# A change to a kernel

A Trainium2 kernel in raw Bass for eight cores. Each change is traced through the code before it is run; then its result is given, and at the end why.

## The inputs

From the reference program:

~~~python
kernel_name = 'mk_sandwich_d1_jaxref_1024_6cc695'
def setup_inputs(seed: int = 0):
    np.random.seed(seed)
    _w = jnp.asarray
    def _L0_attn_setup():
        import jax, jax.numpy as jnp
        import numpy as np
        D_MODEL = 1024
        N_HEADS = 16
        D_HEAD = D_MODEL // N_HEADS
        EPS = 1e-06
        def _phi(x):
            return jax.nn.elu(x) + 1.0
        key = jax.random.key(seed)
        k1, k2, k3 = jax.random.split(key, 3)
        x = jax.random.normal(k1, (4, 4096, D_MODEL), dtype=jnp.float32)
        s = 1.0 / np.sqrt(D_MODEL)
        w_qkv = jax.random.uniform(k2, (3 * D_MODEL, D_MODEL), minval=-s, maxval=s, dtype=jnp.float32)
        w_out = jax.random.uniform(k3, (D_MODEL, D_MODEL), minval=-s, maxval=s, dtype=jnp.float32)
        return {'x': x, 'w_qkv': w_qkv, 'w_out': w_out}
    _L0_attn_in = _L0_attn_setup()
    def _L0_ffn_setup():
        import math
        import jax, jax.numpy as jnp
        import numpy as np
        B, T, D = (4, 4096, 1024)
        H = 16
        HD = D // H
        CAP = int(4096 * 0.125)
        DFF = int(D * 4 * 2 / 3)
        EPS = 1e-06
        def rmsnorm(x, g):
            return x * jax.lax.rsqrt(jnp.mean(x * x, axis=-1, keepdims=True) + EPS) * g
        key = jax.random.key(seed)
        ks = jax.random.split(key, 9)
        s = lambda k, shape: jax.random.normal(k, shape, jnp.float32) * 0.02
        return {'x': jax.random.normal(ks[0], (B, T, D), jnp.float32), 'w_router': s(ks[1], (D,)), 'W_qkv': s(ks[2], (3 * D, D)), 'W_out': s(ks[3], (D, D)), 'g1': jnp.ones((D,), jnp.float32), 'g2': jnp.ones((D,), jnp.float32), 'W1': s(ks[4], (DFF, D)), 'W2': s(ks[5], (DFF, D)), 'W3': s(ks[6], (D, DFF))}
    _L0_ffn_in = _L0_ffn_setup()
    _d = {
        "L0_attn_x": _L0_attn_in["x"],
        "L0_attn_w_qkv": _L0_attn_in["w_qkv"],
        "L0_attn_w_out": _L0_attn_in["w_out"],
        "L0_ffn_w_router": _L0_ffn_in["w_router"],
        "L0_ffn_W_qkv": _L0_ffn_in["W_qkv"],
        "L0_ffn_W_out": _L0_ffn_in["W_out"],
        "L0_ffn_g1": _L0_ffn_in["g1"],
        "L0_ffn_g2": _L0_ffn_in["g2"],
        "L0_ffn_W1": _L0_ffn_in["W1"],
        "L0_ffn_W2": _L0_ffn_in["W2"],
        "L0_ffn_W3": _L0_ffn_in["W3"],
    }
    _x0 = _d["L0_attn_x"]
    _d["L0_attn_x"] = jax.random.normal(jax.random.fold_in(jax.random.key(seed), 1), (16, 2048, 1024), dtype=_x0.dtype)
    del _x0
    return _d
~~~

## The kernel

This version passes the check below. Parts that the changes do not touch are left out, as marked.

~~~python
import contextlib
import numpy as np
import ml_dtypes
import concourse.bass as bass
import concourse.mybir as mybir
from concourse.bass_utils import run_bass_kernel_spmd
from concourse.bass_core_rust import IndirectOffsetOnAxis
# ... lines 8 to 13 stand in the diff
D = 1024
L = 2048
T = 16
DFF = 2730
NFFC = 22
NB = 2
NTI = NB * T
EPS_LN = 1e-5
EPS_RMS = 1e-6
# ... lines 23 to 36 stand in the diff
        return []
# ... lines 38 to 65 left out
    kind, blk, p = key
# ... lines 67 to 106 left out
def build_program():
    nc = bass.Bass("TRN2", target_bir_lowering=False)
    x_in = nc.dram_tensor("x_in", [NB, L, D], F32, kind="ExternalInput")
# ... lines 110 to 119 left out
    wr_in = nc.dram_tensor("wr_in", [128, D], F32, kind="ExternalInput")
    g12_in = nc.dram_tensor("g12_in", [128, 16], F32, kind="ExternalInput")
    c_identb = nc.dram_tensor("c_identb", [128, 128], BF16, kind="ExternalInput")
    c_triu = nc.dram_tensor("c_triu", [128, 128], BF16, kind="ExternalInput")
    c_low = nc.dram_tensor("c_low", [128, 128], BF16, kind="ExternalInput")
# ... lines 125 to 143 stand in the diff
        wq = tkt("wq", [128, 8, 8, 128], BF16)
        wk = tkt("wk", [128, 8, 8, 128], BF16)
        wv = tkt("wv", [128, 8, 1024], BF16)
        wo = tkt("wo", [128, 8, 1024], BF16)
        x_sb = tkt("x_sb", [128, 3, 1024], F32)
        xln = tkt("xln", [128, 2, 1024], BF16)
        xT = tkt("xT", [128, 2, 8, 512], BF16)
        qT = tkt("qT", [128, 2, 8, 512], BF16)
        kT = tkt("kT", [128, 2, 8, 512], BF16)
        vv = tkt("vv", [128, 8, 16, 65], BF16)
        kk = tkt("kk", [128, 2, 1024], BF16)
# ... lines 155 to 163 stand in the diff
        S_sb = tkt("S_sb", [128, 8, 130], BF16)
# ... lines 165 to 171 stand in the diff
        rs2 = tkt("rs2", [128, NTI], F32)
        rs4 = tkt("rs4", [128, NTI], F32)
# ... lines 174 to 193 stand in the diff
        rl2 = sbt("rl2", [128, 8], F32)
        rr2 = sbt("rr2", [128, 8], F32)
        nmx = sbt("nmx", [128, 2, 4, 2, 8], F32)
# ... lines 197 to 200 left out
        mvp = sbt("mvp", [128, 8, 2], F32)
        rlp = sbt("rlp", [128, 8], F32)
        rrp = sbt("rrp", [128, 8], F32)
        offp = sbt("offp", [128, 8], F32)
        xs = sbt("xs", [128, 2, 4, 1024], BF16)
# ... lines 206 to 210 left out
        def slt(name, shape, dt):
            return sel.enter_context(nc.sbuf_tensor(name, shape, dt))
        fwq = slt("fwq_sb", [128, 8, 8, 128], BF16)
# ... lines 214 to 227 stand in the diff
            return ffn.enter_context(nc.sbuf_tensor(name, shape, dt))
        w12 = fft("w12_sb", [128, W12_SLOTS, 8, 128], BF16)
        w3 = fft("w3_sb", [128, NFFC, 1024], BF16)
# ... lines 231 to 249 stand in the diff
        ld_w12 = [sem(f"ld_w12{i}") for i in range(W12_SLOTS)]
        st_sel = [sem(f"st_sel{i}") for i in range(2)]
        v_init = sem("v_init")
        v_mv1, a_rs1, v_xln, p_xt, a_xt = sem("v_mv1"), sem("a_rs1"), sem("v_xln"), sem("p_xt"), sem("a_xt")
        p_qk, a_exp, g_min, v_phi = sem("p_qk"), sem("a_exp"), sem("g_min"), sem("v_phi")
        p_v, a_v, p_kt, a_kk = sem("p_v"), sem("a_v"), sem("p_kt"), sem("a_kk")
        p_at, v_mask, p_o, v_norm = sem("p_at"), sem("v_mask"), sem("p_o"), sem("v_norm")
        p_kv, a_S, p_ot, a_ot = sem("p_kv"), sem("a_S"), sem("p_ot"), sem("a_ot")
        p_wo, a_ao, v_mv2, a_rs2 = sem("p_wo"), sem("a_ao"), sem("v_mv2"), sem("a_rs2")
# ... lines 259 to 265 stand in the diff
        p_sc, a_pt, p_pv, v_fnorm = sem("p_sc"), sem("a_pt"), sem("p_pv"), sem("v_fnorm")
        p_fo, a_fo, p_op, v_op = sem("p_fo"), sem("a_fo"), sem("p_op"), sem("v_op")
        a_rr2, v_hn2, p_h2, v_h2 = sem("a_rr2"), sem("v_hn2"), sem("p_h2"), sem("v_h2")
        p_ffa, a_sil, p_ffg, v_act = sem("p_ffa"), sem("a_sil"), sem("p_ffg"), sem("v_act")
        p_w3, v_xp, v_mvp, a_rrp, v_fin = sem("p_w3"), sem("v_xp"), sem("v_mvp"), sem("a_rrp"), sem("v_fin")
        pa_ctx = contextlib.ExitStack()
        pd = [pa_ctx.enter_context(nc.psum_tensor(f"pd{i}", [128, 512], F32)) for i in range(3)]
        pat = pa_ctx.enter_context(nc.psum_tensor("pat", [128, 2, 512], F32))
        po = pa_ctx.enter_context(nc.psum_tensor("po", [128, 512], F32))
# ... lines 275 to 278 left out
        sc = [ps_ctx.enter_context(nc.psum_tensor(f"sc{i}", [128, 2, 512], F32)) for i in range(2)]
# ... lines 280 to 286 stand in the diff
        def ring_bank(key):
            return pd[RING_NO[key] % 3]
# ... lines 289 to 303 left out
        def done(e, s):
            e.drain().then_inc(s, 1)
        def slot_uses(i, n):
# ... lines 307 to 318 stand in the diff
            return fd[FRING_NO[key] % 2]
# ... lines 320 to 336 left out
        SLOTS = score_order()
# ... lines 338 to 345 left out
        FFN = ffn_order()
        FFN_NO = {key: n for n, key in enumerate(FFN)}
        h1f = h1T[:].bitcast(F32)
        def xp_rows(m):
            return h1f[:, 0, 4 * (m % 2):4 * (m % 2) + 4, :].rearrange("a k e -> a (k e)")
        def fin_rows(m):
            return h1f[:, 1, 4 * (m % 2):4 * (m % 2) + 4, :].rearrange("a k e -> a (k e)")
        def ff_slot(n):
            return ff[(n + 1) % 4]
        def sync_program(e):
            def load_x(n):
                if n >= 3:
                    e.wait_ge(v_xln, n - 2)
# ... lines 359 to 412 stand in the diff
            for p in range(8):
# ... lines 414 to 419 left out
            for k in range(8):
                e.dma_start(out=wo[:, k, :], in_=awo[k]).then_inc(ld_wo, 16)
            def clamp(key):
                m = phi_no(key)
# ... lines 424 to 440 stand in the diff
            for p in range(8):
# ... lines 442 to 447 left out
            def gather(b):
                e.wait_ge(v_selid, b + 1)
                if b:
# ... lines 451 to 459 stand in the diff
                e.dma_start(out=w12[:, i % W12_SLOTS, :, :], in_=w12_in[i].rearrange("a (k e) -> a k e", k=8)
# ... lines 461 to 478 left out
                load_w12(i)
# ... lines 480 to 488 stand in the diff
                    out=out_rows, out_offset=IndirectOffsetOnAxis(selid[:, n:n + 1], 0),
                    in_=fin_rows(n), in_offset=None,
                    element_offset=(n // 4) * L * D).then_inc(st_sel[n % 2], 16)
        def tensor_program(e):
            def claim(key):
                g = RING_NO[key]
                if g >= 3:
                    s, count = ring_read(RING[g - 3])
                    e.wait_ge(s, count)
# ... lines 498 to 504 stand in the diff
                    r = e.matmul(dst[:, k * 128:(k + 1) * 128], xln[:, n % 2, k * 128:(k + 1) * 128], identb[:],
                                 start=True, stop=True, is_transpose=True)
# ... lines 507 to 555 left out
            def scores(j, rnd):
                blk, t = divmod(j, 4)
                e.wait_ge(v_phi, 16 * (blk + 1))
                if 3 * j + rnd:
                    e.wait_ge(v_mask, 3 * j + rnd)
                for i, p in enumerate(ROUNDS[rnd]):
                    for s in range(2):
                        r = e.matmul(pat[:, s, i * 128:(i + 1) * 128],
                                     kT[64 * s:64 * s + 64, blk % 2, p, t * 128:(t + 1) * 128],
# ... lines 565 to 567 left out
            def attend(j, rnd):
# ... lines 569 to 571 left out
                e.wait_ge(v_mask, 3 * j + rnd + 1)
# ... lines 573 to 591 left out
                for p in pairs:
                    c0 = 65 * (p % 4)
                    for s in range(2):
                        r = e.matmul(pS[p // 4][64 * s:64 * s + 64, c0:c0 + 65],
                                     kk[:, j % 2, p * 128 + 64 * s:p * 128 + 64 * s + 64],
                                     vv[:, slot, 2 * p + s, :], start=(first and p % 4 == 0),
# ... lines 598 to 607 stand in the diff
# ... lines 608 to 619 left out
                for key in g[2:3]:
                    dense(key)
# ... lines 622 to 627 stand in the diff
# ... lines 628 to 636 left out
# ... lines 637 to 643 stand in the diff
                    s, count = f_read(FRING[g - 2])
                    e.wait_ge(s, count)
            def slot_claim(key):
                n = SLOT_NO[key]
                if n >= 2:
                    s, count = slot_read(SLOTS[n - 2])
                    e.wait_ge(s, count)
# ... lines 651 to 866 left out
        def vector_program(e):
            def x_stats(n):
                e.wait_ge(ld_x[n % 3], 16 * slot_uses(n, 3))
                if n:
                    e.wait_ge(v_mv1, n)
# ... lines 872 to 883 stand in the diff
# ... lines 884 to 890 left out
                e.scalar_tensor_tensor(dst[:, blk % 2, p, :], ring_bank(key)[:], 0.0, ee[:, m % 3, :],
                                       ALU.max, ALU.add).then_inc(v_phi, 1)
# ... lines 893 to 900 left out
            def normal(j, rnd):
# ... lines 902 to 911 left out
                e.tensor_tensor(oo[:, j % 2, 128 * pairs[0]:128 * pairs[0] + 64 * nh].rearrange(
                                    "a (h e) -> a h e", e=64),
                                src[:, :, 0:64], bass.AP(den, 0, [[6, 128], [1, nh], [0, 64]]),
                                ALU.mult).then_inc(v_norm, 1)
            def ao_stats(w):
                e.wait_ge(a_ao, 2 * w + 2)
# ... lines 918 to 979 stand in the diff
                if now:
# ... lines 981 to 988 left out
# ... lines 989 to 995 stand in the diff
                if now:
# ... lines 997 to 1049 stand in the diff
                e.tensor_scalar(hn[:, t % 2, :], xs[:, b, t, :], rr1[:, n:n + 1], None, ALU.mult).then_inc(v_hn1, 1)
            def gain(kind, b, t, made, s):
# ... lines 1052 to 1054 left out
                e.tensor_tensor(dst[:, b, :, t * 128:(t + 1) * 128],
                                f_bank16((kind, b, t))[:].rearrange("a (k e) -> a k e", k=8),
                                bass.AP(g12, g0, [[16, 128], [1, 8], [0, 128]]), ALU.mult).then_inc(s, 1)
# ... lines 1058 to 1100 left out
            def last_rows(m):
# ... lines 1102 to 1110 left out
                e.drain()
                for half in range(2):
                    e.bn_stats(bnp[:, 6 * half:6 * half + 6], xp_rows(m)[:, half * 512:half * 512 + 512])
# ... lines 1114 to 1136 stand in the diff
                        gain("h1", b, t - 1, p_h1, v_h1)
                gain("h1", b, 3, p_h1, v_h1)
            for b in range(NB):
# ... lines 1140 to 1165 left out
            second_norm(1, 3)
# ... lines 1167 to 1174 stand in the diff
                e.drain()
# ... lines 1176 to 1182 stand in the diff
# ... lines 1183 to 1201 left out
            def k_copy(j):
# ... lines 1203 to 1205 left out
                e.copy(kk[:, j % 2, :], ring_bank16(("kt", j))[:]).then_inc(a_kk, 1)
            def o_copy(w):
# ... lines 1208 to 1210 left out
# ... lines 1211 to 1219 stand in the diff
                    for s in range(2):
                        e.copy(S_sb[64 * s:64 * s + 64, 4 * m:4 * m + 4, 65 * s:65 * s + 65],
                               pS[m][64 * s:64 * s + 64, 0:260].rearrange("a (p e) -> a p e", e=65)).then_inc(a_S, 1)
            def ao_rstd(z):
                e.wait_ge(v_mv2, z + 1)
# ... lines 1225 to 1237 stand in the diff
                x_spread(n)
            for u in range(NPER):
# ... lines 1240 to 1246 stand in the diff
                for key in g[0:1]:
                    evacuate(key)
                if 0 <= w < NTI:
# ... lines 1250 to 1256 stand in the diff
                for key in g[2:3]:
# ... lines 1258 to 1264 stand in the diff
                if n < NTI:
                    x_spread(n)
                if now:
# ... lines 1268 to 1274 left out
            done(e, token_end)
# ... lines 1276 to 1283 stand in the diff
                e.copy((qfT if kind == "fq" else kfT)[:, b, p, :], f_bank((kind, b, p))[:]).then_inc(a_fqk, 1)
            def fv_copy(b, g):
                t, half = divmod(g, 2)
# ... lines 1287 to 1387 left out
def kernel(L0_attn_x, L0_attn_w_qkv, L0_attn_w_out, L0_ffn_w_router,
# ... lines 1389 to 1401 left out
    consts = dict(
        c_identb=np.eye(128, dtype=np.float32).astype(ml_dtypes.bfloat16),
        c_triu=(rows[:, None] <= rows[None, :]).astype(ml_dtypes.bfloat16),
        c_low=later.T.astype(ml_dtypes.bfloat16),
# ... lines 1406 to 1412 stand in the diff
    def pair_chunks(w):
        n = w.shape[0] // 128
        return np.ascontiguousarray(w.reshape(n, 128, 8, 128).transpose(0, 3, 2, 1)).reshape(n, 128, 1024)
# ... lines 1416 to 1435 left out
        wr_in=np.ascontiguousarray(np.tile(wr[None, :], (128, 1))),
        g12_in=np.ascontiguousarray(np.concatenate(
            [np.asarray(L0_ffn_g1, np.float32).reshape(8, 128).T,
             np.asarray(L0_ffn_g2, np.float32).reshape(8, 128).T], axis=1)),
# ... lines 1440 to 1442 left out
    for core in range(8):
# ... lines 1444 to 1449 left out
~~~

## The check

Each version is built for the chip and then run in the instruction-level simulator with its race detector on. The run must end, and the outputs must be finite and agree with the reference within bounds. A version can fail by a data race, a semaphore race, a deadlock, NaN or inf, wrong values, a read of memory that it has not written, or a refusal by the build. The simulator fills memory that was never written with NaN and refuses most reads of bytes that still belong to an earlier tile. The race detector takes semaphore waits and drains, with what follows from them, as order. Queue order serves between TensorE's matmuls and transposes, except in the row-tile case below; on another engine it does not order a compute instruction's write after an earlier compute instruction's read, whatever the distance. It also counts as data races, when nothing orders them, two engines on one PSUM bank and 32-partition quadrant, reads included; two matmuls from different row tiles of one tiling mode into one bank and quadrant; and two Pool instructions in which different Q7 cores both read or both write the same 16 partitions, the cores being counted from each operand's start partition. A wait on an engine's compute instruction covers its earlier compute instructions. Most reads of SBUF or PSUM bytes last written under another tensor's name are refused, padding included.

## Change 1, to the kernel above

~~~diff
--- before.py
+++ after.py
@@ -8,6 +8,7 @@
 F32 = mybir.dt.float32
 BF16 = mybir.dt.bfloat16
 U32 = mybir.dt.uint32
+F16 = mybir.dt.float16
 ALU = mybir.AluOpType
 ACT = mybir.ActivationFunctionType
 AX = mybir.AxisListType
@@ -23,14 +24,16 @@
 EPS_DEN = 1e-6
 NBLK = NTI // 4
 ROUNDS = ((0, 1, 2), (3, 4, 5), (6, 7))
-LAG_J, LAG_W, LAG_Z = 4, 5, 6
-NPER = NTI + LAG_Z
-XW = 1028
+LAG_J, LAG_W, LAG_Z, LAG_Y = 4, 5, 6, 7
+NPER = NTI + LAG_Y
+SW = 5
+M_X, R_3, G_A, S_W = 0, 2, 3, 4
 KOFF = (0, 512, 896, 1152)
 MAXROUNDS = ((0, 1), (2,), (3,))
 EXPROUNDS = ((0,), (1,), (2, 3))
 N_W12 = 2 * NFFC
 W12_SLOTS = 18
+XR = 4
 def dense_of(u):
     blk, t = divmod(u, 4)
     if blk >= NBLK:
@@ -125,19 +128,24 @@
     c_negq = nc.dram_tensor("c_negq", [128, 128], BF16, kind="ExternalInput")
     c_negk = nc.dram_tensor("c_negk", [128, 128], BF16, kind="ExternalInput")
     c_pick = nc.dram_tensor("c_pick", [128, 1024], BF16, kind="ExternalInput")
-    c_iota512 = nc.dram_tensor("c_iota512", [128, 512], F32, kind="ExternalInput")
+    c_identf = nc.dram_tensor("c_identf", [128, 128], F32, kind="ExternalInput")
+    c_iota512 = nc.dram_tensor("c_iota512", [128, 512], F16, kind="ExternalInput")
     c_idpc = nc.dram_tensor("c_idpc", [128, 32], BF16, kind="ExternalInput")
     out = nc.dram_tensor("out", [NB, L, D], F32, kind="ExternalOutput")
-    x1scr = nc.dram_tensor("x1scr", [NB, L, XW], F32)
-    srow_scr = nc.dram_tensor("srow_scr", [NB, 2048], F32)
+    kept_scr = nc.dram_tensor("kept_scr", [NB, 128, T * SW], F32)
     with contextlib.ExitStack() as ctx:
         def sbt(name, shape, dt):
             return ctx.enter_context(nc.sbuf_tensor(name, shape, dt))
         identb = sbt("identb", [128, 128], BF16)
         triu = sbt("triu", [128, 128], BF16)
+        identf = sbt("identf", [128, 128], F32)
+        low = sbt("low", [128, 128], BF16)
         s_pm = sbt("s_pm", [128, 32], F32)
         selid = sbt("selid", [128, 8], U32)
+        keptid = sbt("keptid", [128, 8], U32)
         sumw = sbt("sumw", [128, 1], F32)
+        cnt = sbt("cnt", [128, T, T + 3], F32)
+        rank = sbt("rank", [128, NB, T], F32)
         tok = contextlib.ExitStack()
         def tkt(name, shape, dt):
             return tok.enter_context(nc.sbuf_tensor(name, shape, dt))
@@ -155,9 +163,9 @@
         at_sb = tkt("at_sb", [128, 2, 8, 128], BF16)
         oo = tkt("oo", [128, 2, 1024], BF16)
         oT = tkt("oT", [128, 2, 1024], BF16)
-        ao = tkt("ao", [128, 2, 1024], F32)
-        xr = tkt("xr", [128, 3, XW], F32)
-        yy = tkt("yy", [128, 2, 1024], F32)
+        ao = tkt("ao", [128, 1024], F32)
+        xr = tkt("xr", [128, XR, 1024], F32)
+        sbc = tkt("sbc", [128, 2048], F32)
         ee = tkt("ee", [128, 3, 512], BF16)
         junk_a = tkt("junk_a", [128, 1024], BF16)
         junk_v = tkt("junk_v", [128, 1024], BF16)
@@ -165,7 +173,7 @@
         wrbc = tkt("wrbc", [128, 1024], F32)
         bn6 = tkt("bn6", [128, 2, 12], F32)
         den = tkt("den", [128, 6], F32)
-        mv1 = tkt("mv1", [128, NTI, 2], F32)
+        kept = tkt("kept", [128, NTI, SW], F32)
         mv2 = tkt("mv2", [128, NTI, 2], F32)
         lnv = tkt("lnv", [128, 4, NTI], F32)
         rs1 = tkt("rs1", [128, NTI], F32)
@@ -174,20 +182,22 @@
         ssq = tkt("ssq", [128, NTI], F32)
         dot = tkt("dot", [128, NTI], F32)
         ga = tkt("ga", [128, NTI], F32)
-        ga1 = tkt("ga1", [128, NTI], F32)
+        neg = tkt("neg", [128, NTI], F32)
+        off = tkt("off", [128, NTI], F32)
         gb = tkt("gb", [128, NTI], F32)
         tok.close()
-        low = sbt("low", [128, 128], BF16)
         negq = sbt("negq", [128, 128], BF16)
         negk = sbt("negk", [128, 128], BF16)
         pick = sbt("pick", [128, 8, 128], BF16)
-        iota512 = sbt("iota512", [128, 512], F32)
+        iota512 = sbt("iota512", [128, 512], F16)
         idpc = sbt("idpc", [128, 16, 2], BF16)
         g12 = sbt("g12", [128, 16], F32)
-        cnt = sbt("cnt", [128, 3, 16], F32)
-        rank = sbt("rank", [128, 16], F32)
         selc = sbt("selc", [128, 8], F32)
-        selv = sbt("selv", [128, 4], F32)
+        selv = sbt("selv", [128, 2, 4], F32)
+        back = sbt("back", [128, 8, SW], F32)
+        k1 = sbt("k1", [128, 8], F32)
+        k2 = sbt("k2", [128, 8], F32)
+        k3 = sbt("k3", [128, 8], F32)
         rl = sbt("rl", [128, 8], F32)
         rr1 = sbt("rr1", [128, 8], F32)
         sq2 = sbt("sq2", [128, 8], F32)
@@ -214,14 +224,12 @@
         fwk = slt("fwk_sb", [128, 8, 8, 128], BF16)
         fwv = slt("fwv_sb", [128, 8, 1024], BF16)
         fwo = slt("fwo_sb", [128, 8, 1024], BF16)
-        xg = slt("xg", [128, 4, XW], F32)
+        xg = slt("xg", [128, 4, 1024], F32)
         kfT = slt("kfT", [128, 2, 8, 512], BF16)
         fv = slt("fv", [128, 2, 4, 16, 65], BF16)
         PT = slt("PT", [128, 2, 2, 1280], BF16)
         of = slt("of", [128, 2, 4, 128], BF16)
-        sbc = slt("sbc", [128, 2048], F32)
         oh = slt("oh", [128, 2, 512], BF16)
-        junk_f = slt("junk_f", [128, 2048], BF16)
         sel.close()
         ffn = contextlib.ExitStack()
         def fft(name, shape, dt):
@@ -231,19 +239,18 @@
         act = fft("act", [128, 2, NFFC, 512], BF16)
         sil = fft("sil", [128, 4, 512], BF16)
         ffn.close()
-        xg2 = sbt("xg2", [128, 8, XW], F32)
+        xg2 = sbt("xg2", [128, 8, 1024], F32)
         def sem(name):
             return ctx.enter_context(nc.semaphore(name))
-        ld_const, ld_late = sem("ld_const"), sem("ld_late")
+        ld_ident, ld_const, ld_late = sem("ld_ident"), sem("ld_const"), sem("ld_late")
         ld_wq = [sem(f"ld_wq{p}") for p in range(8)]
         ld_wk = [sem(f"ld_wk{p}") for p in range(8)]
         ld_wv, ld_wo = sem("ld_wv"), sem("ld_wo")
         ld_x = [sem(f"ld_x{i}") for i in range(3)]
-        ld_xr = [sem(f"ld_xr{i}") for i in range(3)]
-        st_out = [sem(f"st_out{i}") for i in range(2)]
-        st_x1 = [sem(f"st_x1{i}") for i in range(3)]
-        st_srow = [sem(f"st_srow{i}") for i in range(2)]
-        ld_srow = sem("ld_srow")
+        ld_xr = [sem(f"ld_xr{i}") for i in range(XR)]
+        st_out = [sem(f"st_out{i}") for i in range(XR)]
+        st_kept = [sem(f"st_kept{i}") for i in range(NB)]
+        ld_back = [sem(f"ld_back{i}") for i in range(4)]
         ld_xg = [sem(f"ld_xg{i}") for i in range(4)]
         ld_xg2 = [sem(f"ld_xg2{i}") for i in range(8)]
         ld_fv, ld_fo, ld_w3 = sem("ld_fv"), sem("ld_fo"), sem("ld_w3")
@@ -259,7 +266,9 @@
         v_x1, a_rs3, v_ssw, a_rs4 = sem("v_x1"), sem("a_rs3"), sem("v_ssw"), sem("a_rs4")
         v_gab, g_y, v_dot, v_score = sem("v_gab"), sem("g_y"), sem("v_dot"), sem("v_score")
         token_end = sem("token_end")
-        v_count, v_hot, p_sel, v_selid = sem("v_count"), sem("v_hot"), sem("p_sel"), sem("v_selid")
+        p_row, v_row = sem("p_row"), sem("v_row")
+        v_hot, p_sel, v_selid = sem("v_hot"), sem("p_sel"), sem("v_selid")
+        v_k2, v_x1g = sem("v_k2"), sem("v_x1g")
         v_finit, a_rr1, v_hn1, p_h1, v_h1 = sem("v_finit"), sem("a_rr1"), sem("v_hn1"), sem("p_h1"), sem("v_h1")
         p_fqk, a_fqk, p_fv, a_fv = sem("p_fqk"), sem("a_fqk"), sem("p_fv"), sem("a_fv")
         p_max, v_max, v_hl, p_nt, a_nt = sem("p_max"), sem("v_max"), sem("v_hl"), sem("p_nt"), sem("a_nt")
@@ -280,7 +289,7 @@
         pv = ps_ctx.enter_context(nc.psum_tensor("pv", [128, 2, 512], F32))
         ps_ctx.close()
         ff = [ctx.enter_context(nc.psum_tensor(f"ff{i}", [128, 2, 512], F32)) for i in range(4)]
-        x1_rows = x1scr.rearrange("b l d -> (b l) d")
+        kept_rows = kept_scr.rearrange("b p (c i) -> (b p c) i", i=SW)
         out_rows = out.rearrange("b l d -> (b l) d")
         RING = ring_order()
         RING_NO = {key: g for g, key in enumerate(RING)}
@@ -307,12 +316,10 @@
             return i // n + 1
         def token_phase_over(e):
             e.wait_ge(token_end, 3)
-            for s in range(2):
-                e.wait_ge(st_out[s], 16 * (NTI // 2))
-            for s in range(3):
-                e.wait_ge(st_x1[s], 16 * slot_uses(NTI - 3 + (s - NTI) % 3, 3))
+            for s in range(XR):
+                e.wait_ge(st_out[s], 16 * (NTI // XR))
             for b in range(NB):
-                e.wait_ge(st_srow[b], 16 * T)
+                e.wait_ge(st_kept[b], 16)
         FRING = select_ring()
         FRING_NO = {key: g for g, key in enumerate(FRING)}
         def f_bank(key):
@@ -359,54 +366,41 @@
                 e.dma_start(out=x_sb[:, n % 3, :],
                             in_=x_in[n // T, (n % T) * 128:(n % T + 1) * 128, :]).then_inc(ld_x[n % 3], 16)
             def load_residual(z):
-                if z >= 3:
-                    e.wait_ge(st_x1[z % 3], 16 * slot_uses(z - 3, 3))
-                    e.wait_ge(g_y, z - 2)
-                e.dma_start(out=xr[:, z % 3, 0:D],
-                            in_=x_in[z // T, (z % T) * 128:(z % T + 1) * 128, :]).then_inc(ld_xr[z % 3], 16)
+                if z >= XR:
+                    e.wait_ge(st_out[z % XR], 16 * slot_uses(z - XR, XR))
+                e.dma_start(out=xr[:, z % XR, :],
+                            in_=x_in[z // T, (z % T) * 128:(z % T + 1) * 128, :]).then_inc(ld_xr[z % XR], 16)
             def store_default(z):
                 e.wait_ge(g_y, z + 1)
                 e.dma_start(out=out[z // T, (z % T) * 128:(z % T + 1) * 128, :],
-                            in_=yy[:, z % 2, :]).then_inc(st_out[z % 2], 16)
-            def store_x1(z):
-                e.wait_ge(v_gab, z + 1)
-                e.wait_ge(a_rs3, z + 1)
-                e.dma_start(out=x1scr[z // T, (z % T) * 128:(z % T + 1) * 128, :],
-                            in_=xr[:, z % 3, :]).then_inc(st_x1[z % 3], 16)
-            def store_score(z):
-                e.wait_ge(v_score, z + 1)
-                e.dma_start(out=bass.AP(srow_scr, z * 128, [[1, 128], [1, 1]]),
-                            in_=s_pm[:, z:z + 1]).then_inc(st_srow[z // T], 16)
+                            in_=xr[:, z % XR, :]).then_inc(st_out[z % XR], 16)
+            def store_kept(b):
+                e.wait_ge(v_score, 16 * b + 16)
+                e.dma_start(out=kept_scr[b], in_=kept[:, 16 * b:16 * b + 16, :].rearrange("a c i -> a (c i)")
+                            ).then_inc(st_kept[b], 16)
             load_x(0)
-            e.dma_start(out=identb[:], in_=c_identb[:, :]).then_inc(ld_const, 16)
+            e.dma_start(out=identb[:], in_=c_identb[:, :]).then_inc(ld_ident, 16)
             load_x(1)
             load_x(2)
-            for dst, src in ((wrbc, wr_in), (triu, c_triu)):
+            for dst, src in ((wrbc, wr_in), (triu, c_triu), (identf, c_identf), (low, c_low)):
                 e.dma_start(out=dst[:], in_=src[:, :]).then_inc(ld_const, 16)
             for n in range(3, 6):
                 load_x(n)
             for u in range(NPER):
-                n, z = u + 4, u - LAG_Z
+                n, z, y = u + 4, u - LAG_Z, u - LAG_Y
                 if n + 2 < NTI:
                     load_x(n + 2)
+                if 0 <= y < NTI:
+                    store_default(y)
                 if 0 <= z + 1 < NTI:
                     load_residual(z + 1)
-                if z >= 1:
-                    store_score(z - 1)
-                    store_default(z - 1)
-                if z >= 0:
-                    store_x1(z)
-            store_score(NTI - 1)
-            store_default(NTI - 1)
+                if y in (T - 1, NTI - 1):
+                    store_kept(y // T)
             token_phase_over(e)
-            for dst, src in ((low, c_low), (negq, c_negq), (negk, c_negk), (iota512, c_iota512), (g12, g12_in)):
+            for dst, src in ((negq, c_negq), (negk, c_negk), (iota512, c_iota512), (g12, g12_in)):
                 e.dma_start(out=dst[:], in_=src[:, :]).then_inc(ld_late, 16)
             e.dma_start(out=idpc[:], in_=c_idpc.rearrange("a (c i) -> a c i", i=2)).then_inc(ld_late, 16)
             e.dma_start(out=pick[:], in_=c_pick.rearrange("a (p k) -> a p k", p=8)).then_inc(ld_late, 16)
-            for b in range(NB):
-                if b:
-                    e.wait_ge(v_count, b)
-                e.dma_start(out=sbc[:], in_=bass.AP(srow_scr, b * 2048, [[0, 128], [1, 2048]])).then_inc(ld_srow, 16)
             for s in range(2):
                 e.wait_ge(st_sel[s], 16 * 4)
         def gpsimd_program(e):
@@ -424,17 +418,15 @@
                 e.wait_ge(a_exp, m + 1)
                 e.tensor_scalar(ee[:, m % 3, :], ee[:, m % 3, :], 1.0, 0.0, ALU.min, ALU.max).then_inc(g_min, 1)
             def default_rows(z):
-                e.wait_ge(v_gab, z + 1)
-                if z >= 2:
-                    e.wait_ge(st_out[z % 2], 16 * slot_uses(z - 2, 2))
-                e.tensor_scalar(yy[:, z % 2, :], xr[:, z % 3, 0:D], ga1[:, z:z + 1], gb[:, z:z + 1],
+                e.wait_ge(v_dot, z + 1)
+                e.tensor_scalar(xr[:, z % XR, :], xr[:, z % XR, :], kept[:, z, G_A:G_A + 1], gb[:, z:z + 1],
                                 ALU.mult, ALU.add).then_inc(g_y, 1)
             for u in range(NPER):
                 z = u - LAG_Z
                 for key in dense_of(u):
                     if key[0] != "v":
                         clamp(key)
-                if z >= 0:
+                if 0 <= z < NTI:
                     default_rows(z)
             done(e, token_end)
             token_phase_over(e)
@@ -451,9 +443,13 @@
                     e.wait_ge(v_hn1, 4 * b)
                 for t in range(4):
                     e.indirect_dma_start(
-                        out=xg[:, t, :], out_offset=None, in_=x1_rows,
+                        out=back[:, 4 * b + t, :], out_offset=None, in_=kept_rows,
+                        in_offset=IndirectOffsetOnAxis(keptid[:, b * 4 + t:b * 4 + t + 1], 0),
+                        element_offset=b * L * SW).then_inc(ld_back[t], 16)
+                    e.indirect_dma_start(
+                        out=xg[:, t, :], out_offset=None, in_=out_rows,
                         in_offset=IndirectOffsetOnAxis(selid[:, b * 4 + t:b * 4 + t + 1], 0),
-                        element_offset=b * L * XW).then_inc(ld_xg[t], 16)
+                        element_offset=b * L * D).then_inc(ld_xg[t], 16)
             def load_w12(i):
                 if i >= W12_SLOTS:
                     e.wait_ge(p_ffg, FFN_NO[((i - W12_SLOTS) // 2, 1)] + 1)
@@ -480,9 +476,11 @@
             e.wait_ge(p_ffg, len(FFN))
             for n in range(8):
                 e.indirect_dma_start(
-                    out=xg2[:, n, :], out_offset=None, in_=x1_rows,
+                    out=xg2[:, n, :], out_offset=None, in_=out_rows,
                     in_offset=IndirectOffsetOnAxis(selid[:, n:n + 1], 0),
-                    element_offset=(n // 4) * L * XW).then_inc(ld_xg2[n], 16)
+                    element_offset=(n // 4) * L * D).then_inc(ld_xg2[n], 16)
+            for n in range(8):
+                e.wait_ge(ld_xg2[n], 16)
             for n in range(8):
                 e.wait_ge(v_fin, n + 1)
                 e.indirect_dma_start(
@@ -498,7 +496,7 @@
             def x_transpose(n):
                 e.wait_ge(v_xln, n + 1)
                 if n == 0:
-                    e.wait_ge(ld_const, 16 * 3)
+                    e.wait_ge(ld_ident, 16)
                 claim(("xt", n))
                 dst = ring_bank16(("xt", n))
                 for k in range(8):
@@ -598,10 +596,18 @@
                                      stop=(p % 4 == 3), skip_group_check=True)
                 if rnd == 2:
                     r.then_inc(p_kv, 1)
+            def score_row(y):
+                e.wait_ge(v_score, y + 1)
+                if y == 0:
+                    e.wait_ge(ld_const, 16 * 4)
+                else:
+                    e.wait_ge(v_row, y)
+                e.matmul(pat[:, 1, 384:512], bass.AP(s_pm, y, [[NTI, 128], [0, 128]]), identf[:],
+                         start=True, stop=True, is_transpose=True).then_inc(p_row, 1)
             for n in range(4):
                 x_transpose(n)
             for u in range(NPER):
-                n, j, w = u + 4, u - LAG_J, u - LAG_W
+                n, j, w, y = u + 4, u - LAG_J, u - LAG_W, u - LAG_Y
                 g = dense_of(u)
                 now = 0 <= j < NTI
                 if now:
@@ -622,6 +628,8 @@
                 if now:
                     attend(j, 1)
                     scores(j, 2)
+                if 0 <= y < NTI:
+                    score_row(y)
                 for key in g[3:4]:
                     dense(key)
                 if 0 <= w < NTI:
@@ -637,7 +645,7 @@
                 for key in g[5:6]:
                     dense(key)
             token_phase_over(e)
-            e.wait_ge(ld_late, 16 * 7)
+            e.wait_ge(ld_late, 16 * 6)
             def f_claim(key):
                 g = FRING_NO[key]
                 if g >= 2:
@@ -872,12 +880,12 @@
                 for c in range(2):
                     e.bn_stats(bn6[:, 0, 6 * c:6 * c + 6], x_sb[:, n % 3, 512 * c:512 * c + 512])
                 e.drain()
-                e.bn_aggr(mv1[:, n, :], bn6[:, 0, :]).then_inc(v_mv1, 1)
+                e.bn_aggr(kept[:, n, M_X:M_X + 2], bn6[:, 0, :]).then_inc(v_mv1, 1)
             def x_normal(n):
                 e.wait_ge(a_rs1, n + 1)
                 if n >= 2:
                     e.wait_ge(p_xt, n - 1)
-                e.tensor_scalar(xln[:, n % 2, :], x_sb[:, n % 3, :], mv1[:, n, 0:1], rs1[:, n:n + 1],
+                e.tensor_scalar(xln[:, n % 2, :], x_sb[:, n % 3, :], kept[:, n, M_X:M_X + 1], rs1[:, n:n + 1],
                                 ALU.subtract, ALU.mult).then_inc(v_xln, 1)
             def phi(key):
                 if key[0] == "v":
@@ -918,62 +926,85 @@
                 if w:
                     e.wait_ge(v_mv2, w)
                 for c in range(2):
-                    e.bn_stats(bn6[:, 1, 6 * c:6 * c + 6], ao[:, w % 2, 512 * c:512 * c + 512])
+                    e.bn_stats(bn6[:, 1, 6 * c:6 * c + 6], ao[:, 512 * c:512 * c + 512])
                 e.drain()
                 e.bn_aggr(mv2[:, w, :], bn6[:, 1, :]).then_inc(v_mv2, 1)
             def residual(z):
-                row = xr[:, z % 3, :]
+                row = xr[:, z % XR, :]
                 e.wait_ge(a_rs2, z + 1)
-                if z >= 3:
-                    e.wait_ge(st_x1[z % 3], 16 * slot_uses(z - 3, 3))
-                e.tensor_tensor(row[:, D + 2:D + 3], mv2[:, z, 0:1], rs2[:, z:z + 1], ALU.mult)
-                e.drain()
-                e.scalar_tensor_tensor(row[:, D:D + 1], mv1[:, z, 0:1], -1.0, row[:, D + 2:D + 3],
+                e.tensor_tensor(off[:, z:z + 1], mv2[:, z, 0:1], rs2[:, z:z + 1], ALU.mult)
+                e.drain()
+                e.scalar_tensor_tensor(neg[:, z:z + 1], kept[:, z, M_X:M_X + 1], -1.0, off[:, z:z + 1],
                                        ALU.mult, ALU.subtract)
-                e.wait_ge(ld_xr[z % 3], 16 * slot_uses(z, 3))
-                e.scalar_tensor_tensor(row[:, 0:D], ao[:, z % 2, :], rs2[:, z:z + 1], row[:, 0:D],
-                                       ALU.mult, ALU.add).then_inc(v_x1, 1)
+                e.wait_ge(ld_xr[z % XR], 16 * slot_uses(z, XR))
+                e.scalar_tensor_tensor(row, ao[:], rs2[:, z:z + 1], row, ALU.mult, ALU.add).then_inc(v_x1, 1)
             def second_var(z):
-                r3 = xr[:, z % 3, D + 1:D + 2]
+                r3 = kept[:, z, R_3:R_3 + 1]
                 e.wait_ge(a_rs3, z + 1)
-                e.scalar_tensor_tensor(xr[:, z % 3, D + 3:D + 4], ssq[:, z:z + 1], r3, r3,
+                e.scalar_tensor_tensor(kept[:, z, S_W:S_W + 1], ssq[:, z:z + 1], r3, r3,
                                        ALU.mult, ALU.mult).then_inc(v_ssw, 1)
             def default_gains(z):
-                row = xr[:, z % 3, :]
                 e.wait_ge(a_rs4, z + 1)
-                e.tensor_tensor(ga[:, z:z + 1], row[:, D + 1:D + 2], rs4[:, z:z + 1], ALU.mult)
-                e.drain()
-                e.tensor_scalar(ga1[:, z:z + 1], ga[:, z:z + 1], 1.0, None, ALU.add)
-                e.scalar_tensor_tensor(gb[:, z:z + 1], ga[:, z:z + 1], row[:, D:D + 1], row[:, D + 2:D + 3],
+                e.tensor_tensor(ga[:, z:z + 1], kept[:, z, R_3:R_3 + 1], rs4[:, z:z + 1], ALU.mult)
+                e.drain()
+                e.tensor_scalar(kept[:, z, G_A:G_A + 1], ga[:, z:z + 1], 1.0, None, ALU.add)
+                e.scalar_tensor_tensor(gb[:, z:z + 1], ga[:, z:z + 1], neg[:, z:z + 1], off[:, z:z + 1],
                                        ALU.mult, ALU.subtract).then_inc(v_gab, 1)
             def score_product(z):
-                e.scalar_tensor_tensor(junk_v[:], xr[:, z % 3, 0:D], 1.0, wrbc[:], ALU.mult, ALU.mult,
+                e.scalar_tensor_tensor(junk_v[:], xr[:, z % XR, :], 1.0, wrbc[:], ALU.mult, ALU.mult,
                                        accum_out=dot[:, z:z + 1]).then_inc(v_dot, 1)
             def score(z):
-                row = xr[:, z % 3, :]
                 e.wait_ge(v_dot, z + 1)
-                e.scalar_tensor_tensor(dot[:, z:z + 1], row[:, D:D + 1], sumw[:], dot[:, z:z + 1],
+                e.scalar_tensor_tensor(dot[:, z:z + 1], neg[:, z:z + 1], sumw[:], dot[:, z:z + 1],
                                        ALU.mult, ALU.add)
                 e.drain()
-                e.tensor_tensor(s_pm[:, z:z + 1], dot[:, z:z + 1], row[:, D + 1:D + 2], ALU.mult).then_inc(v_score, 1)
+                e.tensor_tensor(s_pm[:, z:z + 1], dot[:, z:z + 1], kept[:, z, R_3:R_3 + 1], ALU.mult
+                                ).then_inc(v_score, 1)
+            def row_copy(y):
+                t = y % T
+                e.wait_ge(p_row, y + 1)
+                e.tensor_copy(sbc[:, 128 * t:128 * t + 128], pat[:, 1, 384:512]).then_inc(v_row, 1)
+            def count(y):
+                b, t = divmod(y, T)
+                row = sbc[:, 128 * t:128 * t + 128]
+                s_col = s_pm[:, y:y + 1]
+                e.wait_ge(v_row, y + 1)
+                for c in range(t + 1):
+                    e.tensor_scalar(junk_v[:, 128 * (c % 8):128 * (c % 8) + 128], row, s_pm[:, 16 * b + c:16 * b + c + 1],
+                                    None, ALU.is_gt, ALU.add, accum_out=cnt[:, c, t:t + 1])
+                    if c % 8 == 7:
+                        e.drain()
+                e.drain()
+                e.scalar_tensor_tensor(junk_v[:, 0:128], row, s_col, low[:], ALU.is_equal, ALU.mult,
+                                       accum_out=cnt[:, t, T:T + 1])
+                for half in range(2):
+                    width = min(t - 8 * half, 8) * 128
+                    if width > 0:
+                        e.drain()
+                        e.tensor_scalar(junk_v[:, 0:width], sbc[:, 1024 * half:1024 * half + width], s_col, None,
+                                        ALU.is_ge, ALU.add, accum_out=cnt[:, t, T + 1 + half:T + 2 + half])
+                e.drain()
+                if t == T - 1:
+                    e.tensor_reduce(rank[:, b, :], cnt[:], AX.X, ALU.add)
+                    e.drain()
             e.memset(vv[:, :, :, 64:65], 1.0)
             e.memset(S_sb[:], 0.0)
-            e.memset(xr[:, :, D:XW], 0.0).then_inc(v_init, 1)
+            e.memset(cnt[:], 0.0).then_inc(v_init, 1)
             x_stats(0)
             for n in range(4):
                 x_stats(n + 1)
                 x_normal(n)
                 if n == 0:
-                    e.wait_ge(ld_const, 16 * 3)
+                    e.wait_ge(ld_const, 16 * 4)
                     e.reduce_sum(sumw[:], wrbc[:], AX.X)
                     e.drain()
             for u in range(NPER):
-                n, j, w, z = u + 4, u - LAG_J, u - LAG_W, u - LAG_Z
+                n, j, w, z, y = u + 4, u - LAG_J, u - LAG_W, u - LAG_Z, u - LAG_Y
                 g = dense_of(u)
                 now = 0 <= j < NTI
                 if now:
                     mask(j, 0)
-                if z >= 0:
+                if 0 <= z < NTI:
                     residual(z)
                 for key in g[0:1]:
                     phi(key)
@@ -989,7 +1020,9 @@
                 if now:
                     normal(j, 1)
                     mask(j, 2)
-                if z >= 0:
+                if 0 <= y < NTI:
+                    row_copy(y)
+                if 0 <= z < NTI:
                     second_var(z)
                 for key in g[3:4]:
                     phi(key)
@@ -997,53 +1030,52 @@
                     normal(j, 2)
                 for key in g[4:6]:
                     phi(key)
-                if z >= 0:
+                if 0 <= z < NTI:
                     default_gains(z)
                     score_product(z)
                 if 0 <= w < NTI:
                     ao_stats(w)
-                if z >= 0:
+                if 0 <= z < NTI:
                     score(z)
                 if n + 1 < NTI:
                     x_stats(n + 1)
+                if 0 <= y < NTI:
+                    count(y)
             done(e, token_end)
             token_phase_over(e)
-            def count_above(b):
-                e.wait_ge(ld_srow, 16 * (b + 1))
-                for c in range(16):
-                    s_col = s_pm[:, 16 * b + c:16 * b + c + 1]
-                    if c:
-                        e.tensor_scalar(junk_f[:, 0:128 * c], sbc[:, 0:128 * c], s_col, None, ALU.is_ge, ALU.add,
-                                        accum_out=cnt[:, 0, c:c + 1])
-                    e.tensor_scalar(junk_f[:, 128 * c:2048], sbc[:, 128 * c:2048], s_col, None, ALU.is_gt, ALU.add,
-                                    accum_out=cnt[:, 1, c:c + 1])
-                    e.drain()
-                    e.scalar_tensor_tensor(junk_f[:, 0:128], sbc[:, 128 * c:128 * c + 128], s_col, low[:],
-                                           ALU.is_equal, ALU.mult, accum_out=cnt[:, 2, c:c + 1])
-                    e.drain()
-                e.tensor_tensor(rank[:], cnt[:, 0, :], cnt[:, 1, :], ALU.add)
-                e.drain()
-                e.tensor_tensor(rank[:], rank[:], cnt[:, 2, :], ALU.add).then_inc(v_count, 1)
-                e.drain()
             def one_hot(b):
                 for c in range(16):
                     if 16 * b + c >= 2:
                         e.wait_ge(p_sel, 16 * b + c - 1)
-                    e.tensor_scalar(oh[:, c % 2, :], iota512[:], rank[:, c:c + 1], None, ALU.is_equal
+                    e.tensor_scalar(oh[:, c % 2, :], iota512[:], rank[:, b, c:c + 1], None, ALU.is_equal
                                     ).then_inc(v_hot, 1)
                 e.wait_ge(p_sel, 16 * b + 16)
                 e.tensor_copy(selc[:], pv[:, 0, 0:8])
                 e.drain()
-                e.scalar_tensor_tensor(selv[:], bass.AP(selc, 1, [[8, 128], [2, 4]]), 128.0,
-                                       bass.AP(selc, 0, [[8, 128], [2, 4]]), ALU.mult, ALU.add)
-                e.drain()
-                e.tensor_copy(selid[:, 4 * b:4 * b + 4], selv[:]).then_inc(v_selid, 1)
+                for i in range(2):
+                    e.scalar_tensor_tensor(selv[:, i, :], bass.AP(selc, 1 - i, [[8, 128], [2, 4]]), (128.0, 16.0)[i],
+                                           bass.AP(selc, i, [[8, 128], [2, 4]]), ALU.mult, ALU.add)
+                e.drain()
+                e.tensor_copy(keptid[:, 4 * b:4 * b + 4], selv[:, 1, :])
+                e.tensor_copy(selid[:, 4 * b:4 * b + 4], selv[:, 0, :]).then_inc(v_selid, 1)
+            def undo_gains(b):
+                for t in range(4):
+                    e.wait_ge(ld_back[t], 16 * (b + 1))
+                n = 4 * b
+                e.reciprocal(k2[:, n:n + 4], back[:, n:n + 4, G_A])
+                e.drain()
+                e.tensor_tensor(k1[:, n:n + 4], k2[:, n:n + 4], back[:, n:n + 4, R_3], ALU.mult)
+                e.tensor_tensor(k3[:, n:n + 4], k2[:, n:n + 4], back[:, n:n + 4, M_X], ALU.mult)
+                e.drain()
+                e.tensor_tensor(k3[:, n:n + 4], back[:, n:n + 4, M_X], k3[:, n:n + 4], ALU.subtract
+                                ).then_inc(v_k2, 1)
+                e.drain()
             def first_norm(b, t):
                 n = 4 * b + t
                 e.wait_ge(ld_xg[t], 16 * (b + 1))
                 e.wait_ge(a_rr1, n + 1)
-                e.tensor_scalar(xs[:, b, t, :], xg[:, t, 0:D], xg[:, t, D:D + 1], xg[:, t, D + 1:D + 2],
-                                ALU.add, ALU.mult)
+                e.tensor_scalar(xs[:, b, t, :], xg[:, t, :], back[:, n, M_X:M_X + 1], k1[:, n:n + 1],
+                                ALU.subtract, ALU.mult)
                 e.drain()
                 if n >= 2:
                     e.wait_ge(p_h1, n - 1)
@@ -1114,23 +1146,25 @@
                 e.drain()
                 e.bn_aggr(mvp[:, m, :], bnp[:]).then_inc(v_mvp, 1)
                 e.wait_ge(a_rrp, m + 1)
-                e.wait_ge(ld_xg2[m], 16)
-                e.scalar_tensor_tensor(offp[:, m:m + 1], mvp[:, m, 0:1], rrp[:, m:m + 1], xg2[:, m, D + 2:D + 3],
-                                       ALU.mult, ALU.add)
+                e.tensor_tensor(offp[:, m:m + 1], mvp[:, m, 0:1], rrp[:, m:m + 1], ALU.mult)
                 if m >= 2:
                     e.wait_ge(st_sel[m % 2], 16 * slot_uses(m - 2, 2))
-                e.scalar_tensor_tensor(fin_rows(m), xp_rows(m), rrp[:, m:m + 1], xg2[:, m, 0:D],
+                e.wait_ge(v_x1g, m + 1)
+                e.scalar_tensor_tensor(fin_rows(m), xp_rows(m), rrp[:, m:m + 1], xg2[:, m, :],
                                        ALU.mult, ALU.add)
                 e.drain()
                 e.tensor_scalar(fin_rows(m), fin_rows(m), offp[:, m:m + 1], None,
                                 ALU.subtract).then_inc(v_fin, 1)
+            def residual_again(m):
+                e.wait_ge(ld_xg2[m], 16)
+                e.tensor_scalar(xg2[:, m, :], xg2[:, m, :], k2[:, m:m + 1], k3[:, m:m + 1],
+                                ALU.mult, ALU.add).then_inc(v_x1g, 1)
             e.memset(fv[:, :, :, :, 64:65], 1.0)
-            e.memset(cnt[:, 0, 0:1], 0.0)
             e.memset(hl[:], 0.0).then_inc(v_finit, 1)
-            e.wait_ge(ld_late, 16 * 7)
+            e.wait_ge(ld_late, 16 * 6)
             for b in range(NB):
-                count_above(b)
                 one_hot(b)
+                undo_gains(b)
                 for t in range(4):
                     first_norm(b, t)
                     if t:
@@ -1167,8 +1201,12 @@
             gain("h2", 1, 3, p_h2, v_h2)
             for n in range(len(FFN)):
                 gate(n)
+            residual_again(0)
+            residual_again(1)
             for m in range(8):
                 last_rows(m)
+                if m + 2 < 8:
+                    residual_again(m + 2)
         def scalar_program(e):
             def inv_sqrt(dst, src, tmp, scale, eps, s):
                 e.activation(tmp, src, ACT.Ln, bias=float(eps), scale=scale)
@@ -1176,7 +1214,7 @@
                 e.activation(dst, tmp, ACT.Exp, scale=-0.5).then_inc(s, 1)
             def x_rstd(n):
                 e.wait_ge(v_mv1, n + 1)
-                inv_sqrt(rs1[:, n:n + 1], mv1[:, n, 1:2], lnv[:, 0, n:n + 1], 1.0, EPS_LN, a_rs1)
+                inv_sqrt(rs1[:, n:n + 1], kept[:, n, M_X + 1:M_X + 2], lnv[:, 0, n:n + 1], 1.0, EPS_LN, a_rs1)
             def x_spread(n):
                 e.wait_ge(p_xt, n + 1)
                 blk, t = divmod(n, 4)
@@ -1211,9 +1249,9 @@
                 e.copy(oT[:, w % 2, :], ring_bank16(("ot", w))[:]).then_inc(a_ot, 1)
             def ao_copy(w, half):
                 e.wait_ge(p_wo, 2 * w + half + 1)
-                if w >= 2 and half == 0:
-                    e.wait_ge(v_x1, w - 1)
-                e.copy(ao[:, w % 2, 512 * half:512 * half + 512], ring_bank(("wo", w, half))[:]).then_inc(a_ao, 1)
+                if w and half == 0:
+                    e.wait_ge(v_x1, w)
+                e.copy(ao[:, 512 * half:512 * half + 512], ring_bank(("wo", w, half))[:]).then_inc(a_ao, 1)
             def state_copy(j):
                 e.wait_ge(p_kv, j + 1)
                 for m in range(2):
@@ -1225,13 +1263,13 @@
                 inv_sqrt(rs2[:, z:z + 1], mv2[:, z, 1:2], lnv[:, 1, z:z + 1], 1.0, EPS_LN, a_rs2)
             def x1_square(z):
                 e.wait_ge(v_x1, z + 1)
-                e.activation(junk_a[:], xr[:, z % 3, 0:D], ACT.Square, bias=xr[:, z % 3, D:D + 1],
+                e.activation(junk_a[:], xr[:, z % XR, :], ACT.Square, bias=neg[:, z:z + 1],
                              accum_out=ssq[:, z:z + 1])
                 e.drain()
-                inv_sqrt(xr[:, z % 3, D + 1:D + 2], ssq[:, z:z + 1], lnv[:, 2, z:z + 1], 1.0 / D, EPS_LN, a_rs3)
+                inv_sqrt(kept[:, z, R_3:R_3 + 1], ssq[:, z:z + 1], lnv[:, 2, z:z + 1], 1.0 / D, EPS_LN, a_rs3)
             def second_rstd(z):
                 e.wait_ge(v_ssw, z + 1)
-                inv_sqrt(rs4[:, z:z + 1], xr[:, z % 3, D + 3:D + 4], lnv[:, 3, z:z + 1], 1.0 / D, EPS_LN, a_rs4)
+                inv_sqrt(rs4[:, z:z + 1], kept[:, z, S_W:S_W + 1], lnv[:, 3, z:z + 1], 1.0 / D, EPS_LN, a_rs4)
             e.wait_ge(v_init, 1)
             for n in range(4):
                 x_rstd(n)
@@ -1240,7 +1278,7 @@
                 n, j, w, z = u + 4, u - LAG_J, u - LAG_W, u - LAG_Z
                 g = dense_of(u)
                 now = 0 <= j < NTI
-                if z >= 0:
+                if 0 <= z < NTI:
                     ao_rstd(z)
                 if n < NTI:
                     x_rstd(n)
@@ -1250,7 +1288,7 @@
                     o_copy(w)
                 for key in g[1:2]:
                     evacuate(key)
-                if z >= 0:
+                if 0 <= z < NTI:
                     x1_square(z)
                 if 0 <= w < NTI:
                     ao_copy(w, 0)
@@ -1258,7 +1296,7 @@
                     evacuate(key)
                 for key in g[3:4]:
                     evacuate(key)
-                if z >= 0:
+                if 0 <= z < NTI:
                     second_rstd(z)
                 if 0 <= w < NTI:
                     ao_copy(w, 1)
@@ -1276,8 +1314,8 @@
             token_phase_over(e)
             def first_rstd(b, t):
                 n = 4 * b + t
-                e.wait_ge(ld_xg[t], 16 * (b + 1))
-                inv_sqrt(rr1[:, n:n + 1], xg[:, t, D + 3:D + 4], rl[:, n:n + 1], 1.0 / D, EPS_RMS, a_rr1)
+                e.wait_ge(ld_back[t], 16 * (b + 1))
+                inv_sqrt(rr1[:, n:n + 1], back[:, n, S_W:S_W + 1], rl[:, n:n + 1], 1.0 / D, EPS_RMS, a_rr1)
             def qk_copy(kind, b, p):
                 n = 16 * b + 2 * p + (kind == "fk")
                 e.wait_ge(p_fqk, n + 1)
@@ -1406,7 +1444,8 @@
         c_negq=np.where(later, np.float32(-1e30), np.float32(0)).astype(ml_dtypes.bfloat16),
         c_negk=np.where(later.T, np.float32(-1e30), np.float32(0)).astype(ml_dtypes.bfloat16),
         c_pick=pick.reshape(128, 1024).astype(ml_dtypes.bfloat16),
-        c_iota512=np.tile(np.arange(512, dtype=np.float32)[None, :], (128, 1)),
+        c_identf=np.eye(128, dtype=np.float32),
+        c_iota512=np.tile(np.arange(512, dtype=np.float16)[None, :], (128, 1)),
         c_idpc=idpc.reshape(128, 32).astype(ml_dtypes.bfloat16),
     )
     aw = np.asarray(L0_attn_w_qkv, np.float32)
~~~

### Trace

1. Hunks in order.
 - Constants: F16, LAG_Y=7, NPER=39, SW=5, XR=4.
 - DRAM: `c_identf`, fp16 iota; `kept_scr` replaces `x1scr` and `srow_scr`.
 - SBUF: `identf`, `low` and `keptid` added or moved; `cnt` [128,16,19], `rank` [128,2,16]; `ao` single, `xr` four slots, `yy` gone, `sbc` in the token phase, `kept`, `neg`, `off`, `back`, `k1` to `k3`.
 - Semaphores: `ld_ident`, `st_out`×4, `st_kept`, `ld_back`, `p_row`, `v_row`, `v_k2`, `v_x1g`.
 - Sync: residual loads and stores, `store_kept`. Pool: `default_rows` in place, two gathers per t, `xg2` waits.
 - TensorE: `score_row` into `pat[:, 1, 384:512]`. VectorE: `row_copy`, `count`, `undo_gains`, `residual_again`. ScalarE: `ao_copy` wait, `kept` and `back` operands.

2. Constant loads. `ld_const` now counts `wrbc, triu, identf, low`: four times 16 = 64, matching `16 * 4`. `ld_ident` reaches 16 by one DMA. The late set is negq, negk, iota512, g12, idpc, pick: six, matching `16 * 6`. These counts agree.

3. `xr` slots. z=0..3 load without a wait; z=4 takes slot 0 and waits `st_out[0] >= 16`, the store of row 0. At u=10 sync issues `store_default(3)` and then `load_residual(5)`, slot 1, whose store of row 1 went out at u=8. The last, z=31, takes slot 3 and needs 16*7, from rows 3..27. `token_phase_over` wants 16*8 for each slot, and each slot stores eight rows. No cycle shows here.

4. Does Pool overwrite `xr` before its readers end? `default_rows` waits `v_dot >= z+1`, incremented by `score_product`, the last VectorE reader. `x1_square` on ScalarE precedes `a_rs3`, which VectorE took before `v_ssw`, so it is behind `v_dot` too. `gb` and G_A come before `v_dot` on VectorE, and a wait covers earlier instructions. Ordered.

5. `ao` single buffer. `ao_copy(w,0)` waits `v_x1 >= w`, so `residual(w-1)` has read it; that residual comes after `ao_stats(w-1)` on VectorE. At u=6, w=1, `residual(0)` runs in the same period before the copy is needed. It closes.

6. `count`. For y=0: c=0 writes `cnt[:,0,0]`, then the `low` term; the half width is 0. For y=15: c=0..15 write sixteen entries; junk slices repeat after c=7, where a drain stands. Halves are 8*128 and 7*128 wide. Tiles before t use ge and later ones gt, which is the tie rule of the removed code. For block 1 the same entries are rewritten, and the zeros from the memset remain elsewhere. Reading `sbc` columns 0..1920 at t=15 needs rows 0..15 copied, and they are. `rank` is drained.

7. Indices. The kept row order is (p c), p*16+c; `selv[:,1,:]` is selc[0]*16 + selc[1], and `selv[:,0,:]` is selc[1]*128 + selc[0]. `kept_rows` with offset b*L*SW agrees with [NB,128,T*SW]. The gathered output row is G_A*x1+gb, where gb = (G_A-1)*neg - off and neg = -mean - off, so gb = -(G_A-1)*mean - G_A*off. Dividing by G_A and adding mean - mean/G_A gives x1 - off. That matches the old final row minus its offset, so dropping the D+2 term from `offp` is consistent. `first_norm` subtracts M_X and scales by R_3/G_A: (G_A*x1 - (G_A-1)*mean - G_A*off - mean)/G_A = x1 - mean - off. Correct.

8. Final gathers against scatters into `out`: Pool now waits all eight `ld_xg2` before the first scatter. That order is closed.

9. The new PSUM user. `pat` is [128,2,512] F32, so `pat[:, 1, :]` is one whole 2 KiB bank. `scores` writes `pat[:, s, i * 128:(i + 1) * 128]`, columns 0..383, so 384..511 share no bytes with it. They do share the bank and all four quadrants. Is `score_row` kept apart in time from VectorE's reads of that bank?

10. Period u=7: j=3, y=0. TensorE order: `attend(3,1)`, `scores(3,2)`, `score_row(0)`. `scores(3,2)` waits `v_mask >= 11`, meaning mask(3,1) is done. `score_row(0)` waits `v_score >= 1` and `ld_const >= 64`. VectorE incremented `v_score` for row 0 at the end of period 6, before any mask of j=3. Neither wait mentions mask(3,2), which raises `v_mask` to 12.

11. VectorE order in the same period: `normal(3,1)`, `mask(3,2)`, `row_copy(0)`. mask's body is left out, but `v_mask` guards the reuse of `pat`, and the mask needs both s halves for `at_sb` [128,2,8,128]; it follows the scores of its round. It becomes ready when `scores(3,2)` ends, which is just when TensorE writes `pat[:, 1, 384:512]`. `row_copy` waits `p_row`, but it stands after the mask and cannot order the mask behind the transpose. The next TensorE wait for `v_mask >= 12` is in `attend(3,2)`, after `score_row`.

12. Middle trip u=20: j=16, y=13. `score_row(13)` waits `v_score >= 14` and `v_row >= 13`, both met in period 19. `mask(16,2)` is again unordered against it. At u=35, j=31, y=28, the same. At u=36..38 there is no mask, so those rows are clean. The Trainium skill's PSUM page says different engines on one bank and quadrant collide even at disjoint columns, reads included, and guards must be by bank.

13. The reverse side: `row_copy(0)` reads bank 1 after mask(3,2); `scores(4,0)` waits only `v_mask >= 12`. Intervening ring claims, whose lines are left out, may order it. Step 11 does not depend on them.

14. Weighing: the index algebra, counters and slot reuse close. The transpose into bank 1 of `pat` beside the round-2 mask read has no ordering edge in either direction, from u=7 on. The forecast is a race report on that PSUM bank, before any values are compared.

Verdict before the run: it fails with a data race (chance of passing: 10 in 100).

### Result

The version failed with a data race.

~~~text
PsumBankConflict: PSUM bank conflict (core 0): DVE READ(pat) and the earlier PE WRITE(pat) both use PSUM bank 4, partitions 0-31, and nothing orders them: the earlier instruction is PE instruction #751 and engine DVE is only synchronized with PE instructions through #750.
Prior Instruction I-1231 :  PE Matmult out=[dt.float32@pat_set+896:[[1024, 128], [1, 128]]] in=[dt.float32@identf_set:[[128, 128], [1, 128]], dt.float32@s_pm_set:[[32, 128], [0, 128]]] start_tensor_calc=True stop_tensor_calc=True is_transpose=True tile_size=(128, 128) tile_position=(0, 0)  update:S[p_row]++1
Current Instruction I-10036 : DVE TensorTensor out=[dt.bfloat16@at_sb_set+768:[[2048, 128], [1024, 2], [1, 256]]] in=[dt.float32@pat_set:[[1024, 128], [512, 2], [1, 256]], dt.bfloat16@triu_set:[[128, 128], [0, 2], [0, 2], [1, 128]]] op=AluOpType.mult  update:S[v_mask]++1
~~~

## Trying a fix

Steps 10 and 11 found it: PE #751, `score_row` (+896 is `pat[:, 1, 384:512]`), is unordered against the round-2 DVE mask read. Supply a wait for that round, 3 * (y + 4) masks capped at 3 * NTI. Step 13's reverse edge, `row_copy` before the next `scores`, needs one on `v_row`.

~~~diff
--- before.py
+++ after.py
@@ -554,4 +554,6 @@
             def scores(j, rnd):
                 blk, t = divmod(j, 4)
+                if rnd == 0 and j > LAG_Y - LAG_J:
+                    e.wait_ge(v_row, j - (LAG_Y - LAG_J))
                 e.wait_ge(v_phi, 16 * (blk + 1))
                 if 3 * j + rnd:
@@ -599,4 +601,5 @@
             def score_row(y):
                 e.wait_ge(v_score, y + 1)
+                e.wait_ge(v_mask, 3 * min(y + LAG_Y - LAG_J + 1, NTI))
                 if y == 0:
                     e.wait_ge(ld_const, 16 * 4)
~~~

At y=0 the transpose waits for 12 masks, and `scores(4, 0)` then waits for `v_row` 1. VectorE reaches `mask(3, 2)` before `row_copy(0)`, and neither needs a later TensorE instruction, so no cycle appears. The last rows wait for 96 masks, all made by u=35. A second fault in the new gathers, the in-place rows or a left-out line could still show; the traced algebra and counts speak against it. Chance of passing: 80 in 100.

The patched version passed the check.

The run confirms that the two waits together give a version that passes; it was not run on a chip. Neither hunk was run alone, so the need for the `v_row` wait is not proven by a run. The patch cures the fault by real order and keeps the change whole. It gives up the overlap of `score_row`, and of the TensorE work behind it, with the round-2 mask. The forecast's claim that no cycle appears rested partly on the left-out body of `mask`; the run bears it out.

## Why change 1 failed

The rule is in the check and in the Trainium skill's PSUM page: two engines on one bank and quadrant collide even at disjoint columns, with wrong reads and an error status. Before the change, the `v_mask` wait in `scores` held each round behind the mask before it. The change adds `score_row`, a new write to the same bank, and gave it no such wait. On a chip the fault would show when the two accesses overlap in time; this version was not run there.

The trace in hindsight. The forecast was right, by the real cause. Steps 9 to 11 decided it.

Step 6 has one false line: "Reading `sbc` columns 0..1920 at t=15 needs rows 0..15 copied". The two ge counts read 1024+896 columns, 0 to 1919, from rows 0 to 14; row 15 is the separate slice 1920 to 2047. Nothing follows from it.

Step 11 inferred the mask's reads from left-out lines; the message bears the read out. Step 13 says that `scores(4,0)` waits only `v_mask >= 12`, which is false: the printed `e.wait_ge(v_phi, 16 * (blk + 1))` also makes it wait `v_phi >= 32`. That count is the same for j=4 to 7, so it cannot order the round 0 of each token tile behind its own `row_copy`. Step 13 left the reverse side open on left-out ring claims. The results do not settle whether those claims order it, and the patched version closes it with the `v_row` wait.

To carry over. When a new matmul or transpose goes into spare columns of a PSUM bank in use, list every other engine's access to that bank in the 32-partition quadrants that the new write touches, and find the waits that order each one before or after it, directly or through other instructions, since disjoint columns do not separate them.
